# A change to a kernel

A Trainium2 kernel in raw Bass. Each change is traced through the code before it is run; then its result is given, and at the end why.

## The inputs

From the reference program:

~~~python
kernel_name = 'mk_flamingo_gated_d1_seqx_r4_84fd6c'
~~~

The reference program's inputs, by name, type and shape:

~~~text
x: float32 [4, 1024, 256]
ctx_768: float32 [4, 77, 192]
g_xattn: float32 [1]
g_ffn: float32 [1]
L0_xattn_ln1_g: float32 [256]
L0_xattn_ln1_b: float32 [256]
L0_xattn_ln2_g: float32 [192]
L0_xattn_ln2_b: float32 [192]
L0_xattn_Wq: float32 [256, 256]
L0_xattn_bq: float32 [256]
L0_xattn_Wk: float32 [192, 256]
L0_xattn_bk: float32 [256]
L0_xattn_Wv: float32 [192, 256]
L0_xattn_bv: float32 [256]
L0_xattn_Wo: float32 [256, 256]
L0_xattn_bo: float32 [256]
L0_ffn_gate_w: float32 [256, 8]
L0_ffn_gate_b: float32 [8]
L0_ffn_w1: float32 [8, 256, 1024]
L0_ffn_b1: float32 [8, 1024]
L0_ffn_w2: float32 [8, 1024, 256]
L0_ffn_b2: float32 [8, 256]
~~~

## The kernel

This version passes the check below. Parts that the changes do not touch are left out, as marked.

~~~python
import concourse.bass as bass
from concourse import mybir
from contextlib import ExitStack
def gated_attention_and_routed_experts(
    nc, x, ctx_768, g_xattn, g_ffn, ln1_g, ln1_b, ln2_g, ln2_b, Wq, bq, Wk, bk, Wv, bv, Wo, bo,
    gate_w, gate_b, w1, b1, w2, b2, out,
):
    F32, F16, I32, U32 = mybir.dt.float32, mybir.dt.float16, mybir.dt.int32, mybir.dt.uint32
    ALU = mybir.AluOpType
    ACT = mybir.ActivationFunctionType
    AX = mybir.AxisListType
    ds = bass.ds
    P = 128
    B, L, D = x.shape
    _, LC, DC = ctx_768.shape
    E, _, H = w1.shape
    KO = 2
    T = L // P
    NT = B * T
    ND = D // P
    NH = H // P
# ... lines 22 to 26 left out
    PS = HT * P
    S = (KO * B * L + E * (PS - 1)) // PS
    SP = HT * S + 2
# ... lines 30 to 35 stand in the diff
    U = 4
    LOOPS = (S - 3) // U
    HC = 512 // PS
    NHB = NH // HC
    assert ND == 2 and NBLK == 2 and B * L == 4096 and LC <= P and NC <= 512
    xrows = nc.dram_tensor("xrows", (B * L + P, XW), F32, kind="Internal").ap()
    sums = nc.dram_tensor("sums", (B * L + P, D), F32, kind="Internal").ap()
    with ExitStack() as ctx:
        def sb(name, shape, dt=F32):
            return ctx.enter_context(nc.sbuf_tensor(name, shape, dt))
        def sem(name):
            return ctx.enter_context(nc.semaphore(name))
        bank = [ctx.enter_context(nc.psum_tensor(f"bank{i}", [P, 512], F32)) for i in range(8)]
        w1h = sb("w1h", [P, E * ND * H], F16)
        w1l = sb("w1l", [P, E * ND * H], F16)
        w2h = sb("w2h", [P, E * NH * D], F16)
        w2l = sb("w2l", [P, E * NH * D], F16)
        RAW = ND * H + NH * D
        pool0 = sb("pool0", [P, 2 * RAW])
        raw = [pool0[:, i * RAW:(i + 1) * RAW] for i in range(2)]
# ... lines 56 to 75 left out
        ones = sb("ones", [P, P])
        ones16 = sb("ones16", [P, P], F16)
        zero16 = sb("zero16", [P, P], F16)
        before16 = sb("before16", [P, P], F16)
        iotaR = sb("iotaR", [P, P], F16)
        iotaJ = sb("iotaJ", [P, E * JE], F16)
        iota_e = sb("iota_e", [P, E])
# ... lines 83 to 93 left out
        tg = sb("tg", [P, 2])
# ... lines 95 to 99 left out
        gbr = sb("gbr", [P, E])
# ... lines 101 to 129 left out
        xb = [sb(f"xb{i}", [P, T, D]) for i in range(1)]
        xext = sb("xext", [P, T, XW])
        xhat = [xext[:, i, 0:D] for i in range(T)]
# ... lines 133 to 139 left out
        mv = sb("mv", [P, T, 2])
        vv = sb("vv", [P, T])
        rs = sb("rs", [P, T])
# ... lines 143 to 146 left out
        lg = sb("lg", [P, T, E])
        lgd = sb("lgd", [P, T, E])
        ex = sb("ex", [P, T, E])
        mx = sb("mx", [P, T, 8])
        ix = sb("ix", [P, T, 8], U32)
        ixf = sb("ixf", [P, KO, T])
        oh = sb("oh", [P, KO, T, E])
        msk = sb("msk", [P, T, E])
        msk16 = sb("msk16", [P, T, E], F16)
        gs = sb("gs", [P, T])
        gr = sb("gr", [P, T])
        ge = sb("ge", [P, T, E])
        macc = sb("macc", [P, E], F16)
        msum = sb("msum", [P, E])
        ohp = sb("ohp", [P, KO * T, E])
        lp = sb("lp", [P, KO * T])
        lpi = sb("lpi", [P, KO * T], I32)
        ri = sb("ri", [P, KO * T], I32)
        ji = sb("ji", [P, KO * T], I32)
        rf = sb("rf", [P, KO * T])
        jf = sb("jf", [P, KO * T])
# ... lines 168 to 174 stand in the diff
        bnd = sb("bnd", [P, 2])
        bnd2 = sb("bnd2", [P, 2], I32)
        sclr = sb("sclr", [P, 2])
        scl = sb("scl", [P, 2])
        gg = sb("gg", [P, 1])
        b1raw = sb("b1raw", [P, E * NH])
# ... lines 181 to 204 left out
        s_const = sem("s_const")
        s_zrow = sem("s_zrow")
        s_zst = sem("s_zst")
# ... lines 208 to 215 left out
        s_b1k = sem("s_b1k")
# ... lines 217 to 246 left out
        s_rs = sem("s_rs")
        s_nm = sem("s_nm")
        s_xhat = sem("s_xhat")
# ... lines 250 to 262 left out
        s_xn = sem("s_xn")
        s_t2 = sem("s_t2")
        s_xnT = sem("s_xnT")
        s_lg = sem("s_lg")
        s_lgb = sem("s_lgb")
        s_mx8 = sem("s_mx8")
        s_ix = sem("s_ix")
        s_ixf = sem("s_ixf")
        s_lgd = sem("s_lgd")
        s_ex = sem("s_ex")
        s_oh = sem("s_oh")
        s_msk = sem("s_msk")
        s_m16 = sem("s_m16")
        s_gs = sem("s_gs")
        s_gr = sem("s_gr")
        s_gtg = sem("s_gtg")
# ... lines 279 to 285 stand in the diff
        s_lpi = sem("s_lpi")
        s_ri = sem("s_ri")
        s_ji = sem("s_ji")
        s_rf = sem("s_rf")
        s_cf = sem("s_cf")
# ... lines 291 to 296 stand in the diff
        s_nrm = sem("s_nrm")
        s_nrmc = sem("s_nrmc")
        s_bnd = sem("s_bnd")
# ... lines 300 to 341 left out
        g_turn = sem("g_turn")
# ... lines 343 to 346 left out
        s_raw = [sem(f"s_raw{k}") for k in range(EB)]
        g_xg = [sem(f"g_xg{u}") for u in range(U)]
        def tile_tokens(ap, b):
            return ap[ds(b * L, L), :].rearrange("(p i) d -> p i d", p=P)
# ... lines 351 to 354 left out
        def some(count):
            return not (isinstance(count, int) and count <= 0)
# ... lines 357 to 360 left out
        def _(sp):
            def row(ap, n):
                return ap.rearrange("(a n) -> a n", a=1).to_broadcast([P, n])
            sp.dma_start(ctx_s[0:LC, :, :], ctx_768.rearrange("b l d -> l b d")).then_inc(s_ctx, 16)
            sp.dma_start(ln2r[:, 0, :], row(ln2_g, DC)).then_inc(s_ctx, 16)
            sp.dma_start(ln2r[:, 1, :], row(ln2_b, DC)).then_inc(s_ctx, 16)
            for j, g in enumerate((g_xattn, g_ffn)):
                sp.dma_start(gates_in[:, j:j + 1], row(g, 1)).then_inc(s_small, 16)
            sp.dma_start(bor, row(bo, D)).then_inc(s_small, 16)
            sp.dma_start(gbr[:], row(gate_b, E)).then_inc(s_small, 16)
            with nc.allow_non_contiguous_dma(reason="columns of small vectors"):
                for dst, src in ((ln1c[:, 0:ND], ln1_g), (ln1c[:, ND:2 * ND], ln1_b), (bqc[:], bq),
                                 (bkc[:], bk), (bvc[:], bv)):
                    sp.dma_start(dst, src.rearrange("(c p) -> p c", p=P)).then_inc(s_small, 16)
            for dst, src in ((Wk_s, Wk), (Wv_s, Wv)):
                sp.dma_start(dst[:, 0, :], src[0:P, :]).then_inc(s_w, 16)
                sp.dma_start(dst[0:DC2, 1, :], src[P:DC, :]).then_inc(s_w, 16)
            for dst, src in ((Wq_s, Wq), (Wo_s, Wo), (gw_s, gate_w)):
                sp.dma_start(dst[:], src.rearrange("(c p) n -> p c n", p=P)).then_inc(s_w, 16)
            sp.dma_start(b1row, b1.rearrange("e (c p) -> (e c) p", p=P)).then_inc(s_b1, 16)
            sp.dma_start(xb[0][:], tile_tokens(x_rows, 0)).then_inc(s_x, 16)
            def load_x(b):
                sp.dma_start(xb[0][:], tile_tokens(x_rows, b)).then_inc(s_x, 16)
            def load_expert(b, k):
                sp.dma_start(raw[k][:, 0:ND * H].rearrange("p (c h) -> p c h", c=ND),
                             w1_v[:, ds((b * EB + k) * ND, ND), :]).then_inc(s_raw[k], 16)
                sp.dma_start(raw[k][:, ND * H:].rearrange("p (c h) -> p c h", c=NH),
                             w2_v[:, ds((b * EB + k) * NH, NH), :]).then_inc(s_raw[k], 16)
                sp.dma_start(b2s[:, ds((b * EB + k) * D, D)],
                             b2[ds(b * EB + k, 1), :].to_broadcast([P, D])).then_inc(s_raw[k], 16)
            def store_x1(b):
# ... lines 392 to 399 stand in the diff
            load_expert(0, 0)
            load_expert(0, 1)
            def next_batch(b):
                store_x1(b)
# ... lines 404 to 412 stand in the diff
            with sp.Fori(1, B - 1) as b:
# ... lines 414 to 426 stand in the diff
            g.memset(xext[:, 0, :], 0.0).then_inc(s_zrow, 1)
            g.memset(ident[:], 0.0).then_inc(s_const, 1)
            g.memset(ones[:], 1.0).then_inc(s_const, 1)
            g.memset(incl[:], 1.0).then_inc(s_const, 1)
            g.memset(own_e[:], 1.0).then_inc(s_const, 1)
            g.memset(ones16[:], 1.0).then_inc(s_const, 1)
            g.memset(zero16[:], 0.0).then_inc(s_const, 1)
# ... lines 434 to 439 stand in the diff
                   allow_small_or_imprecise_dtypes=True).then_inc(s_const, 1)
            g.iota(iota_e[:], [[1, E]], base=0, channel_multiplier=0,
                   allow_small_or_imprecise_dtypes=True).then_inc(s_const, 1)
            g.iota(iota_s[:], [[1, SP]], base=0, channel_multiplier=0,
                   allow_small_or_imprecise_dtypes=True).then_inc(s_const, 1)
            hb_ = B // 2
            g.iota(tokv[:, 0:hb_ * T], [[L, hb_], [1, T]], base=-B * L // 2, channel_multiplier=T,
                   allow_small_or_imprecise_dtypes=True).then_inc(s_const, 1)
# ... lines 448 to 454 stand in the diff
                            pattern=[[1, P]], channel_multiplier=-1).then_inc(s_cst2, 1)
            g.affine_select(out=incl[:], in_=incl[:], compare_op=ALU.is_ge, fill=0.0, base=0,
                            pattern=[[1, E], [-1, E]], channel_multiplier=0).then_inc(s_cst2, 1)
# ... lines 458 to 461 left out
                            pattern=[[-P, NBLK], [JE, E]], channel_multiplier=-1).then_inc(s_cst3, 1)
            pool.wait_ge(s_mv2, 2)
            g.tensor_tensor(rs2[0:LC, :], rs2[0:LC, :], neghalf[0:LC, 0:B], ALU.pow).then_inc(s_rs2, 1)
# ... lines 465 to 474 stand in the diff
                    g.tensor_tensor(rs[:, lo:hi], vv[:, lo:hi], neghalf[:, lo:hi], ALU.pow).then_inc(s_rs3, 1)
                root(b, 1)
# ... lines 477 to 484 stand in the diff
                for h in range(HT):
                    g.tensor_copy(idx[u * HT + h][:], idx_tab[:, ds(s * HT + h, 1)]).then_inc(g_ix, 1)
                pool.wait_ge(g_ix, (s + 1) * HT)
                pool.sem_inc(g_turn)
                for h in range(HT):
                    g.indirect_dma_start(out=xg[u][:, h, :], out_offset=None, in_=xrows,
                                         in_offset=bass.IndirectOffsetOnAxis(ap=idx[u * HT + h][:, 0:1], axis=0)
                                         ).then_inc(g_xg[u], 16)
            def scatter(s, u):
                at = [idx_out[u % 2 * HT + h] for h in range(HT)]
                for h in range(HT):
                    g.tensor_copy(at[h][:], idx_tab[:, ds(s * HT + h, 1)]).then_inc(g_ix2, 1)
                pool.wait_ge(g_ix2, (s + 1) * HT)
                pool.wait_ge(g_y2, s + 1)
                for h in range(HT):
                    if some(s * HT + h):
                        pool.wait_ge(g_out, (s * HT + h) * 16)
                    pool.sem_inc(g_turn)
                    g.indirect_dma_start(out=sums, out_offset=bass.IndirectOffsetOnAxis(ap=at[h][:, 0:1], axis=0),
                                         in_=y2[u % 2][:, h, :], in_offset=None, compute_op=ALU.add).then_inc(g_out, 16)
            for s in range(U):
                gather(s, s)
            def step(s, u, i=None, last=False):
# ... lines 508 to 523 left out
        def _(act):
            a = nc.scalar
            act.wait_ge(s_small, 16 * 9)
            a.activation(tg[:], gates_in[:], ACT.Tanh).then_inc(s_tanh, 1)
# ... lines 528 to 537 left out
            a.copy(b1raw[:], bank[7][:, 0:E * NH]).then_inc(s_b1c, 1)
# ... lines 539 to 544 left out
            for c in range(ND):
                act.wait_ge(s_kq, c + 1)
# ... lines 547 to 569 stand in the diff
                    act.wait_ge(s_p2, b * T)
# ... lines 571 to 578 stand in the diff
                        act.wait_ge(s_sc, b * T + i - 1)
                    else:
                        if some(b * T):
                            act.wait_ge(s_lg, b * T)
# ... lines 583 to 604 stand in the diff
                if some(NHB * (s - 1)):
                    act.wait_ge(g_mm1, NHB * (s - 1))
                a.copy(xh[u % 2], bank[6 + u % 2][:, 0:ND * PS]).then_inc(g_xh, 1)
            def h_hi(s, u):
                for j in range(NHB):
                    act.wait_ge(g_hb, NHB * s + j + 1)
                    if some(s - 1):
                        act.wait_ge(g_mm2, s - 1)
                    a.activation(hh[u % 2][:, j * 512:(j + 1) * 512], hb[j], ACT.Relu).then_inc(g_hh, 1)
            def y_scale(s, u):
                act.wait_ge(g_y1, s + 1)
                act.wait_ge(g_q, s + 1)
                if some((s - 1) * HT * 16):
                    act.wait_ge(g_out, (s - 1) * HT * 16)
                for h in range(HT):
# ... lines 620 to 627 stand in the diff
                if not (isinstance(s, int) and s + 1 >= S):
                    h_hi(s + 1, u + 1)
# ... lines 630 to 640 left out
        def _(dve):
            v = nc.vector
            def first_norms(b):
                dve.wait_ge(s_x, (b + 1) * 16)
                for lo, hi in PARTS:
                    for i in range(lo, hi):
                        v.bn_stats(st[:, i, :], xb[0][:, i, :]).then_inc(s_st, 1)
                    dve.wait_ge(s_st, b * T + hi)
                    v.memset(tick[:], 0)
                    for i in range(lo, hi):
                        v.bn_aggr(mv[:, i, :], st[:, i, :]).then_inc(s_mv, 1)
                    dve.wait_ge(s_mv, b * T + hi)
                    v.tensor_scalar(vv[:, lo:hi], mv[:, lo:hi, 1], 1.0 + EPS, EPS * EPS, ALU.mult, ALU.add).then_inc(s_vv, 1)
# ... lines 654 to 656 left out
            dve.wait_ge(s_st2, B)
            for b in range(B):
# ... lines 659 to 665 stand in the diff
                v.tensor_scalar(ctx_s[0:LC, b, :], ctx_s[0:LC, b, :], mv2[0:LC, b, 0:1], rs2[0:LC, b:b + 1],
                                ALU.subtract, ALU.mult).then_inc(s_x2, 1)
            dve.wait_ge(s_x2, B)
            v.tensor_tensor(ctx_s[0:LC, :, :], ctx_s[0:LC, :, :],
                            ln2r[0:LC, 0:1, :].to_broadcast([LC, B, DC]), ALU.mult).then_inc(s_x2g, 1)
            dve.wait_ge(s_x2g, 1)
            v.tensor_tensor(ctx_s[0:LC, :, :], ctx_s[0:LC, :, :],
                            ln2r[0:LC, 1:2, :].to_broadcast([LC, B, DC]), ALU.add).then_inc(s_x2b, 1)
            v.tensor_copy(pnum[:], jpos_i[:]).then_inc(s_pn, 1)
            dve.wait_ge(s_pn, 1)
            v.tensor_scalar(empty[:], pnum[:], float(B * L // 2 + 1), None, ALU.add).then_inc(s_pn, 1)
# ... lines 677 to 681 left out
            v.tensor_tensor(uq[:], bank[7][:, 0:ND], bqc[:], ALU.add).then_inc(s_uc, 1)
            dve.wait_ge(s_b1c, 1)
            v.tensor_copy(b1s[:], b1raw[:]).then_inc(s_b1k, 1)
            first_norms(0)
            dve.wait_ge(s_tanh, 1)
            for b in range(B):
                dve.wait_ge(s_vo, b + 1)
                v.tensor_tensor(VO[0:LC, b * D:(b + 1) * D], bank[b % 2][0:LC, 0:D], bor[0:LC, :], ALU.add).then_inc(s_voc, 1)
            dve.wait_ge(s_voc, B)
            v.tensor_scalar(VO[0:LC, :], VO[0:LC, :], tg[0:LC, 0:1], None, ALU.mult).then_inc(s_vob, 1)
            def norms_of_expert(b, k):
                e = b * EB + k
                dve.wait_ge(s_nrm, e + 1)
# ... lines 695 to 697 left out
            def scales(b, k):
                e = b * EB + k
                dve.wait_ge(s_pow, e + 1)
                v.scalar_tensor_tensor(bnd[:, 0:1], nrm[:, 0:1], float(D) ** 0.5, nrm[:, 2:3], ALU.mult,
                                       ALU.add).then_inc(s_bnd, 1)
# ... lines 703 to 708 left out
                v.reciprocal(sclr[:], bnd2[:].bitcast(F32)).then_inc(s_sclr, 1)
# ... lines 710 to 712 left out
                v.tensor_scalar(scl[:, 0:1], sclr[:, 0:1], 2.0 ** 14, None, ALU.mult)
                v.tensor_scalar(scl[:, 1:2], sclr[:, 1:2], 2.0 ** 13, None, ALU.mult).then_inc(s_scl, 1)
            def lo_scales(b, k):
                e = b * EB + k
                dve.wait_ge(s_scl, e + 1)
                v.tensor_tensor(gg[:], scl[:, 0:1], scl[:, 1:2], ALU.mult).then_inc(s_gg, 1)
                v.tensor_scalar(b1s[:, ds(e * NH, NH)], b1s[:, ds(e * NH, NH)], scl[:, 0:1], None, ALU.mult).then_inc(s_b1e, 1)
                dve.wait_ge(s_gg, e + 1)
                v.reciprocal(inv[:, ds(e, 1)], gg[:]).then_inc(s_inve, 1)
                v.tensor_scalar(b2s[:, ds(e * D, D)], b2s[:, ds(e * D, D)], gg[:], None, ALU.mult).then_inc(s_b2e, 1)
            def lo_piece(b, k, n, pieces=T):
                e = b * EB + k
                j, m = divmod(n, pieces // 2)
                wh, wl, size = ((w1h, w1l, ND * H), (w2h, w2l, NH * D))[j]
                w = size // (pieces // 2)
                if m == 0:
                    dve.wait_ge(s_hi1, 2 * e + j + 1)
                ins = v.scalar_tensor_tensor(wl[:, ds(e * size + m * w, w)],
                                             raw[k][:, j * ND * H + m * w:j * ND * H + (m + 1) * w], scl[:, j:j + 1],
                                             wh[:, ds(e * size + m * w, w)], ALU.mult, ALU.subtract)
                if n == pieces - 1:
                    ins.then_inc(s_lo, 1)
            def lo_parts(b, k):
# ... lines 736 to 741 stand in the diff
                    v.tensor_tensor(ohp[:, k * T:(k + 1) * T, :], oh[:, k, :, :],
                                    bank[4][:, 128:128 + T * E].rearrange("p (t e) -> p t e", t=T), ALU.mult).then_inc(s_ohp, 1)
                dve.wait_ge(s_ohp, 2 * (b + 1))
                v.tensor_reduce(lp[:], ohp[:], AX.X, ALU.add).then_inc(s_lp, 1)
                v.tensor_reduce(msum[:], msk[:].rearrange("p t e -> p e t"), AX.X, ALU.add).then_inc(s_msum, 1)
# ... lines 747 to 749 left out
                v.tensor_tensor(macc[:], macc[:], msum[:], ALU.add).then_inc(s_macc, 1)
# ... lines 751 to 754 left out
                v.tensor_copy(rf[:], ri[:]).then_inc(s_rf, 1)
# ... lines 756 to 758 left out
                v.scalar_tensor_tensor(cf[:], ixf[:].rearrange("p k t -> p (k t)"), float(JE), jf[:], ALU.mult,
                                       ALU.add).then_inc(s_cf, 1)
                dve.wait_ge(s_cf, b + 1)
# ... lines 762 to 770 stand in the diff
            def residual(b, i):
                dve.wait_ge(s_o, b * T + i + 1)
                v.scalar_tensor_tensor(xb[0][:, i, :], bank[2 + i % 2][:, 0:D], rsum[:, i:i + 1], xb[0][:, i, :],
                                       ALU.mult, ALU.add).then_inc(s_x1, 1)
            def stats3(b, i):
                dve.wait_ge(s_x1, b * T + i + 1)
                v.bn_stats(st[:, i, :], xb[0][:, i, :]).then_inc(s_st3, 1)
                if i == PARTS[0][1] - 1:
                    variance3(b, 0)
            def variance3(b, f):
                lo, hi = PARTS[f]
                dve.wait_ge(s_st3, b * T + hi)
                v.memset(tick[:], 0)
                for i in range(lo, hi):
                    v.bn_aggr(mv[:, i, :], st[:, i, :]).then_inc(s_mv3, 1)
                dve.wait_ge(s_mv3, b * T + hi)
# ... lines 787 to 813 stand in the diff
                dve.wait_ge(s_pr, (b + 1) * T)
                v.reciprocal(rsum[:], psum_p[:]).then_inc(s_rsum, 1)
# ... lines 816 to 831 left out
                for i in range(T):
                    for f, (lo, hi) in enumerate(PARTS):
                        if i == lo:
                            dve.wait_ge(s_rs3, NPT * b + f + 1)
                    v.tensor_scalar(xext[:, i, 0:D], xb[0][:, i, :], mv[:, i, 0:1], rs[:, i:i + 1], ALU.subtract,
                                    ALU.mult).then_inc(s_xn, 1)
# ... lines 838 to 880 stand in the diff
            dve.wait_ge(s_cnt, 1)
            v.tensor_scalar(ntf[:], bank[5][:, 0:E], float(PS - 1), None, ALU.add).then_inc(s_r1, 1)
# ... lines 883 to 890 left out
            v.tensor_tensor(cum, incl[:], ntf[:].rearrange("p (a e) -> p a e", a=1).to_broadcast([P, E, E]),
                            ALU.mult).then_inc(s_r2, 1)
            dve.wait_ge(s_r2, 1)
            v.tensor_reduce(endf[:], cum, AX.X, ALU.add).then_inc(s_r3, 1)
            dve.wait_ge(s_r3, 1)
            v.tensor_tensor(begf[:], endf[:], ntf[:], ALU.subtract).then_inc(s_r4, 1)
            dve.wait_ge(s_r4, 1)
            dve.wait_ge(s_cst3, 1)
            for j, src in enumerate((begf, ntf)):
                v.tensor_tensor(pick[:, j, :, :], own_e[:], src[:].rearrange("p (a e) -> p a e", a=1).to_broadcast(
                    [P, NBLK, E]), ALU.mult).then_inc(s_r5, 1)
            dve.wait_ge(s_r5, 2)
            v.tensor_reduce(picked[:], pick, AX.X, ALU.add).then_inc(s_r6, 1)
            dve.wait_ge(s_r6, 1)
            v.tensor_scalar(tgt[:], picked[:, 0, :], jpos[:, 0:1], None, ALU.add).then_inc(s_r7, 1)
            v.tensor_scalar(bad[:], picked[:, 1, :], jpos[:, 0:1], 1000.0, ALU.is_le, ALU.mult).then_inc(s_r7, 1)
            dve.wait_ge(s_r7, 2)
            v.tensor_tensor(tgv[:], tgt[:], bad[:], ALU.add).then_inc(s_r8, 1)
# ... lines 909 to 937 left out
            def x_lo(s, u, i=None):
                e = dve.value_load(eid[0:1, ds(s * HT, 1)], min_val=0, max_val=E - 1)
                if some(s - 3):
                    dve.wait_ge(g_y2, s - 3)
                dve.wait_ge(g_xg[u % U], (turn_of(s, u, i) + 1) * HT * 16)
                v.tensor_tensor(q[u % U][:], xg[u % U][:, :, ds(e + D, 1)].rearrange("p h a -> p (h a)"),
                                inv[:, ds(e, 1)].to_broadcast([P, HT]), ALU.mult).then_inc(g_q, 1)
                dve.wait_ge(g_xh, s + 1)
                v.tensor_tensor(xl[u % 2], bank[6 + u % 2][:, 0:ND * PS], xh[u % 2], ALU.subtract).then_inc(g_xl, 1)
            def h_parts(s, u, first=False):
                e = dve.value_load(eid[0:1, ds(s * HT, 1)], min_val=0, max_val=E - 1)
                pb = u % 2
                for j in range(NHB):
# ... lines 951 to 953 left out
                    v.tensor_tensor(hb[j].rearrange("p (c t) -> p c t", c=HC),
                                    bank[j][:, :].rearrange("p (c t) -> p c t", c=HC),
                                    b1s[:, ds(e * NH + HC * j, HC)].rearrange("p (c a) -> p c a", a=1).to_broadcast([P, HC, PS]),
                                    ALU.add).then_inc(g_hb, 1)
                for j in range(NHB):
                    dve.wait_ge(g_hh, NHB * s + j + 1)
                    v.scalar_tensor_tensor(hl[pb][:, j * 512:(j + 1) * 512], hb[j], 0.0, hh[pb][:, j * 512:(j + 1) * 512],
                                           ALU.max, ALU.subtract).then_inc(g_hl, 1)
            def y_sum(s, u, i=None):
                e = dve.value_load(eid[0:1, ds(s * HT, 1)], min_val=0, max_val=E - 1)
                if some(s - 1):
                    dve.wait_ge(g_y2, s - 1)
                dve.wait_ge(g_mm2, s + 1)
                v.tensor_tensor(y1[u % 2], bank[4 + u % 2][:, :].rearrange("p (h d) -> p h d", h=HT),
# ... lines 968 to 975 stand in the diff
                if not (isinstance(s, int) and s + 1 >= S):
                    h_parts(s + 1, u + 1)
# ... lines 978 to 986 left out
        def _(pe):
# ... lines 988 to 1006 left out
            t.transpose(bank[7][:, 0:E * NH], b1row, ident[0:E * NH, 0:E * NH]).then_inc(s_b1T, 1)
# ... lines 1008 to 1037 left out
            pe.wait_ge(s_kqc, ND)
            def norms(b, k):
                e = b * EB + k
# ... lines 1041 to 1053 stand in the diff
                    pe.wait_ge(ready, b * T + i + 1)
                    if some(b * T + i - 1 if i >= 2 else b * T):
                        pe.wait_ge(free, b * T + i - 1 if i >= 2 else b * T)
                    for c in range(ND):
                        mm = t.transpose(bank[i % 2][:, c * P:(c + 1) * P], src[:, c * P:(c + 1) * P], ident[:])
                    mm.then_inc(done, 1)
                def scores(i):
# ... lines 1061 to 1063 left out
                    else:
                        if some(b * T):
                            pe.wait_ge(s_x1, b * T)
                    o = bank[2 + i % 2][:, 0:LC]
                    for c in range(ND):
                        t.matmul(o, xT[i % 2][:, c, :], KQ[c][:, ds(b * LC, LC)], start=c == 0, stop=False)
                    t.matmul(o, ones[0:1, :], cst[0:1, ds(b * LC, LC)], start=False, stop=True).then_inc(s_sc, 1)
                if some(b * T):
                    pe.wait_ge(s_xnT, b * T)
# ... lines 1073 to 1080 stand in the diff
                norms(b, 0)
                def attend(i):
                    pe.wait_ge(s_prT, b * T + i + 1)
# ... lines 1084 to 1087 left out
                    t.matmul(bank[2 + i % 2][:, 0:D], prT[i % 2][0:LC, :], VO[0:LC, ds(b * D, D)], start=True,
# ... lines 1089 to 1099 left out
                def logits(i):
                    pe.wait_ge(s_xnT, b * T + i + 1)
                    if i == 0:
                        if some(2 * b):
# ... lines 1104 to 1107 left out
                    mm.then_inc(s_lg, 1)
                pe.wait_ge(s_prT, (b + 1) * T)
                for i in range(T):
                    turn(xext[:, i, :], i, s_xn, s_t2, s_xnT)
# ... lines 1112 to 1130 stand in the diff
                mm = t.matmul(bank[6 + k][:, 0:P], zero16[:], zero16[:], start=False, stop=True)
            mm.then_inc(s_ltt, 1)
            pe.wait_ge(s_macc, B)
            t.matmul(bank[5][:, 0:E], ones16[:], macc[:], start=True, stop=True).then_inc(s_cnt, 1)
# ... lines 1135 to 1141 left out
            def turn_rows(s, u, i=None):
                pe.wait_ge(g_xg[u % U], (turn_of(s, u, i) + 1) * HT * 16)
                if some(s - 1):
                    pe.wait_ge(g_xl, s - 1)
                for c in range(ND):
                    for h in range(HT):
                        mm = t.transpose(bank[6 + u % 2][:, c * PS + h * P:c * PS + (h + 1) * P],
                                         xg[u % U][:, h, c * P:(c + 1) * P], ident[:])
                mm.then_inc(g_T, 1)
            def expert_of(s):
                return pe.value_load(eid[0:1, ds(s * HT, 1)], min_val=0, max_val=E - 1)
            def hidden(s, u, e):
                pb = u % 2
                pe.wait_ge(g_xl, s + 1)
                for j in range(NHB):
                    if some(NHB * (s - 1) + j + 1):
                        pe.wait_ge(g_hb, NHB * (s - 1) + j + 1)
                    for c2 in range(HC):
                        c = HC * j + c2
                        o = bank[j][:, c2 * PS:(c2 + 1) * PS]
                        for dc in range(ND):
                            at = ds(e * (ND * H) + (dc * H + c * P), P)
# ... lines 1164 to 1166 left out
                            mm = t.matmul(o, w1l[:, at], xh[pb][:, xs], start=False, stop=dc == ND - 1)
                    mm.then_inc(g_mm1, 1)
            def output(s, u, e):
                pb = u % 2
                if some(s - 1):
                    pe.wait_ge(g_y1, s - 1)
                pe.wait_ge(g_hl, NHB * (s + 1))
                for h in range(HT):
                    o = bank[4 + pb][:, h * D:(h + 1) * D]
                    for c in range(NH):
                        at = ds(e * (NH * D) + c * D, D)
                        hs = slice(c * PS + h * P, c * PS + (h + 1) * P)
                        t.matmul(o, hh[pb][:, hs], w2h[:, at], start=c == 0, stop=False)
                        t.matmul(o, hh[pb][:, hs], w2l[:, at], start=False, stop=False)
# ... lines 1181 to 1188 stand in the diff
                after = None
                if not (isinstance(s, int) and s + 1 >= S):
                    after = expert_of(s + 1)
# ... lines 1192 to 1226 left out
~~~

## The check

Each version is built for the chip and then run in the instruction-level simulator with its race detector on. The run must end, and the outputs must be finite and agree with the reference within bounds. A version can fail by a data race, a semaphore race, a deadlock, NaN or inf, wrong values, a read of memory that it has not written, or a refusal by the build. The simulator fills memory that was never written with NaN and refuses most reads of bytes that still belong to an earlier tile.

## Change 1, to the kernel above

~~~diff
--- before.py
+++ after.py
@@ -30,6 +30,8 @@
     XW = D + E
     PARTS = ((0, T // 2), (T // 2, T))
     NPT = len(PARTS)
+    LAG = 3
+    HOTS = [range(3 * i, KO * T if i == T - LAG - 1 else 3 * i + 3) for i in range(T - LAG)]
     EPS = 1e-5
     SCALE = float(Wq.shape[1]) ** -0.5
     EB = E // B
@@ -168,7 +170,7 @@
         cf = sb("cf", [P, KO * T])
         Roh = [sb(f"Roh{i}", [P, P], F16) for i in range(2)]
         Joh = [sb(f"Joh{i}", [P, E * JE], F16) for i in range(2)]
-        ssq = sb("ssq", [P, 4])
+        ssq = sb("ssq", [P, 6])
         tick = sb("tick", [P, 1])
         bsq = sb("bsq", [P, NH])
         nrm = sb("nrm", [P, 3])
@@ -279,7 +281,8 @@
         s_ge = sem("s_ge")
         s_gx = sem("s_gx")
         s_outd = sem("s_outd")
-        s_xrd = sem("s_xrd")
+        s_xrx = sem("s_xrx")
+        s_xrg = sem("s_xrg")
         s_pos = sem("s_pos")
         s_ohp = sem("s_ohp")
         s_lp = sem("s_lp")
@@ -291,6 +294,7 @@
         s_msum = sem("s_msum")
         s_macc = sem("s_macc")
         s_R = sem("s_R")
+        s_J = sem("s_J")
         s_inv = sem("s_inv")
         s_ltt = sem("s_ltt")
         s_ssq = sem("s_ssq")
@@ -392,8 +396,11 @@
                 sp.wait_ge(s_x1, (b + 1) * T)
                 sp.dma_start(tile_tokens(sums, b), xb[0][:]).then_inc(s_outd, 16)
             def store_rows(b):
+                sp.wait_ge(s_xn, (b + 1) * T)
+                sp.dma_start(tile_tokens(xrows, b)[:, :, 0:D], xext[:, :, 0:D]).then_inc(s_xrx, 16)
+            def store_gates(b):
                 sp.wait_ge(s_gx, b + 1)
-                sp.dma_start(tile_tokens(xrows, b), xext[:]).then_inc(s_xrd, 16)
+                sp.dma_start(tile_tokens(xrows, b)[:, :, D:XW], xext[:, :, D:XW]).then_inc(s_xrg, 16)
             sp.wait_ge(s_zrow, 1)
             sp.dma_start(xrows[B * L:B * L + P, :], xext[:, 0, :]).then_inc(s_zst, 16)
             sp.dma_start(sums[B * L:B * L + P, :], xext[:, 0, 0:D]).then_inc(s_zst, 16)
@@ -404,9 +411,10 @@
                 sp.wait_ge(s_outd, (b + 1) * 16)
                 sp.wait_ge(s_xn, (b + 1) * T)
                 load_x(b + 1)
+                store_rows(b)
                 sp.wait_ge(s_lo, 2 * b + 1)
                 load_expert(b + 1, 0)
-                store_rows(b)
+                store_gates(b)
                 sp.wait_ge(s_lo, 2 * b + 2)
                 load_expert(b + 1, 1)
             next_batch(0)
@@ -414,13 +422,15 @@
                 next_batch(b)
             store_x1(B - 1)
             store_rows(B - 1)
+            store_gates(B - 1)
             sp.wait_ge(g_out, S * HT * 16)
             for b in range(B):
                 sp.dma_start(out_rows[b * L:(b + 1) * L, :].rearrange("(p r) d -> p (r d)", p=P),
                              sums[b * L:(b + 1) * L, :].rearrange("(p r) d -> p (r d)", p=P)).then_inc(s_final, 16)
             sp.wait_ge(s_final, B * 16)
             sp.wait_ge(s_outd, B * 16)
-            sp.wait_ge(s_xrd, B * 16)
+            sp.wait_ge(s_xrx, B * 16)
+            sp.wait_ge(s_xrg, B * 16)
         @block.gpsimd
         def _(pool):
             g = nc.gpsimd
@@ -434,6 +444,7 @@
             g.memset(neghalf[:], -0.5).then_inc(s_const, 1)
             g.memset(half[:], 0.5).then_inc(s_const, 1)
             g.memset(macc[:], 0.0).then_inc(s_const, 1)
+            g.memset(ssq[:], 0.0).then_inc(s_const, 1)
             g.iota(iotaR[:], [[1, P]], base=0, channel_multiplier=0,
                    allow_small_or_imprecise_dtypes=True).then_inc(s_const, 1)
             g.iota(iotaJ[:], [[1, E * JE]], base=0, channel_multiplier=0,
@@ -448,7 +459,7 @@
             g.iota(tokv[:, hb_ * T:], [[L, hb_], [1, T]], base=1, channel_multiplier=T,
                    allow_small_or_imprecise_dtypes=True).then_inc(s_const, 1)
             g.iota(jpos_i[:], [[0, 1]], base=0, channel_multiplier=1).then_inc(s_const, 1)
-            pool.wait_ge(s_const, 16)
+            pool.wait_ge(s_const, 17)
             g.affine_select(out=ident[:], in_=ident[:], compare_op=ALU.not_equal, fill=1.0, base=0,
                             pattern=[[-1, P]], channel_multiplier=1).then_inc(s_cst2, 1)
             g.affine_select(out=before16[:], in_=ones16[:], compare_op=ALU.is_ge, fill=0.0, base=-1,
@@ -465,10 +476,29 @@
             def root(b, k):
                 pool.wait_ge(s_nrmc, b * EB + k + 1)
                 g.tensor_tensor(nrm[:], nrm[:], half[:, 0:1].to_broadcast([P, 3]), ALU.pow).then_inc(s_pow, 1)
+            def place_hots(b):
+                pool.wait_ge(s_cf, b + 1)
+                for n in range(KO * T):
+                    if n >= 2:
+                        pool.wait_ge(s_inv, b * KO * T + n - 1)
+                    if n != 1:
+                        pool.sem_inc(g_turn)
+                    g.tensor_scalar(Roh[n % 2][:], iotaR[:], rf[:, n:n + 1], None, ALU.is_equal).then_inc(s_R, 1)
             def norms(b):
                 for f, (lo, hi) in enumerate(PARTS):
                     pool.wait_ge(s_vv, NPT * b + f + 1)
                     g.tensor_tensor(rs[:, lo:hi], vv[:, lo:hi], neghalf[:, lo:hi], ALU.pow).then_inc(s_rs, 1)
+                    if f == 0:
+                        pool.wait_ge(s_zst, 32)
+                        if some(b * 16):
+                            pool.wait_ge(s_xrx, b * 16)
+                    pool.wait_ge(s_rs, NPT * b + f + 1)
+                    pool.sem_inc(g_turn)
+                    for i in range(lo, hi):
+                        g.tensor_scalar(xhat[i], xb[0][:, i, :], mv[:, i, 0:1], rs[:, i:i + 1], ALU.subtract,
+                                        ALU.mult).then_inc(s_xhat, 1)
+                if not isinstance(b, int):
+                    place_hots(b - 1)
                 root(b, 0)
                 for f, (lo, hi) in enumerate(PARTS):
                     pool.wait_ge(s_vv3, NPT * b + f + 1)
@@ -477,8 +507,10 @@
             norms(0)
             with pool.Fori(1, B) as b:
                 norms(b)
+            place_hots(B - 1)
             pool.wait_ge(s_idx, 1)
-            pool.wait_ge(s_xrd, B * 16)
+            pool.wait_ge(s_xrx, B * 16)
+            pool.wait_ge(s_xrg, B * 16)
             pool.wait_ge(s_outd, B * 16)
             pool.wait_ge(s_zst, 32)
             def gather(s, u):
@@ -547,23 +579,30 @@
                 a.activation(KQ[c][:], bank[4 + c][:, 0:NC], ACT.Copy, scale=ln1s[:, c:c + 1]).then_inc(s_kqc, 1)
             act.wait_ge(s_cp, 1)
             a.mul(cst[:], bank[6][0:1, 0:NC], SCALE).then_inc(s_cc, 1)
-            def squares(b, k):
-                act.wait_ge(s_raw[k], (b + 1) * 48)
-                if some(b * EB + k):
-                    act.wait_ge(s_nrm, b * EB + k)
-                if k == 0:
-                    act.wait_ge(s_b1k, 1)
-                for j, junk in enumerate((w1l, w2l)):
-                    src = raw[k][:, j * ND * H:(j + 1) * ND * H]
-                    a.activation(junk[:, ds((b * EB + k) * ND * H, ND * H)], src, ACT.Square, accum_out=ssq[:, j:j + 1])
-                a.activation(bsq[:], b1raw[:, ds((b * EB + k) * NH, NH)], ACT.Square,
-                             accum_out=ssq[:, 2:3]).then_inc(s_ssq, 1)
+            def squares(b, k, part):
+                e = b * EB + k
+                if part == 0:
+                    act.wait_ge(s_raw[k], (b + 1) * 48)
+                    if some(e):
+                        act.wait_ge(s_nrm, e)
+                    if k == 0:
+                        act.wait_ge(s_b1k, 1)
+                j, m = part % 2, part // 2
+                n = ND * H // 2
+                a.activation((w1l, w2l)[j][:, ds(e * 2 * n + m * n, n)],
+                                   raw[k][:, (2 * j + m) * n:(2 * j + m + 1) * n], ACT.Square,
+                                   accum_out=ssq[:, 3 * m + j:3 * m + j + 1])
+                if part == 3:
+                    a.activation(bsq[:], b1raw[:, ds(e * NH, NH)], ACT.Square, accum_out=ssq[:, 2:3]).then_inc(s_ssq, 1)
             def hi_parts(b, k):
                 act.wait_ge(s_scl, b * EB + k + 1)
                 a.activation(w1h[:, ds((b * EB + k) * ND * H, ND * H)], raw[k][:, 0:ND * H], ACT.Copy,
                              scale=scl[:, 0:1]).then_inc(s_hi1, 1)
                 a.activation(w2h[:, ds((b * EB + k) * NH * D, NH * D)], raw[k][:, ND * H:], ACT.Copy,
                              scale=scl[:, 1:2]).then_inc(s_hi1, 1)
+            def gate_exp(b):
+                act.wait_ge(s_lgd, b + 1)
+                a.activation(ex[:], lgd[:], ACT.Exp).then_inc(s_ex, 1)
             def softmax_exp(b, i):
                 act.wait_ge(s_nm, b * T + i + 1)
                 if some(b * T):
@@ -571,8 +610,7 @@
                 a.activation(pr[i], bank[2 + i % 2][:, 0:LC], ACT.Exp, bias=nms[:, i:i + 1],
                              accum_out=psum_p[:, i:i + 1]).then_inc(s_pr, 1)
             def batch(b):
-                if not isinstance(b, int):
-                    squares(b, 0)
+                last = None if isinstance(b, int) else b - 1
                 for i in range(T):
                     act.wait_ge(s_t1, b * T + i + 1)
                     if i >= 2:
@@ -583,22 +621,28 @@
                     a.copy(xT[i % 2][:], bank[i % 2][:, 0:ND * P].rearrange("p (c t) -> p c t", c=ND)).then_inc(s_xT, 1)
                     if i >= 2:
                         softmax_exp(b, i - 2)
+                    if last is not None:
+                        if i == 1:
+                            gate_exp(last)
+                        if i in (2, 3, 4, 5):
+                            squares(b, 0, i - 2)
                 softmax_exp(b, T - 2)
                 softmax_exp(b, T - 1)
                 hi_parts(b, 0)
-                squares(b, 1)
+                for part in range(4):
+                    squares(b, 1, part)
                 for i in range(T):
                     act.wait_ge(s_t2, b * T + i + 1)
                     if i >= 2:
                         act.wait_ge(s_lg, b * T + i - 1)
                     a.copy(xT[i % 2][:], bank[i % 2][:, 0:ND * P].rearrange("p (c t) -> p c t", c=ND)).then_inc(s_xnT, 1)
-                act.wait_ge(s_lgd, b + 1)
-                a.activation(ex[:], lgd[:], ACT.Exp).then_inc(s_ex, 1)
                 hi_parts(b, 1)
-            squares(0, 0)
+            for part in range(4):
+                squares(0, 0, part)
             batch(0)
             with act.Fori(1, B) as b:
                 batch(b)
+            gate_exp(B - 1)
             act.wait_ge(s_lo, 2 * B)
             def x_hi(s, u):
                 act.wait_ge(g_T, s + 1)
@@ -620,8 +664,8 @@
                     ins = a.activation(y2[u % 2][:, h, :], y1[u % 2][:, h, :], ACT.Copy, scale=q[u % U][:, h:h + 1])
                 ins.then_inc(g_y2, 1)
             x_hi(0, 0)
+            x_hi(1, 1)
             h_hi(0, 0)
-            x_hi(1, 1)
             def step(s, u, i=None):
                 if not (isinstance(s, int) and s + 2 >= S):
                     x_hi(s + 2, u)
@@ -659,7 +703,7 @@
                 ins = v.bn_aggr(mv2[0:LC, b, :], st2[0:LC, b, :])
             ins.then_inc(s_mv2, 1)
             dve.wait_ge(s_mv2, 1)
-            dve.wait_ge(s_const, 16)
+            dve.wait_ge(s_const, 17)
             v.tensor_scalar(rs2[0:LC, :], mv2[0:LC, :, 1], EPS, None, ALU.add).then_inc(s_mv2, 1)
             dve.wait_ge(s_rs2, 1)
             for b in range(B):
@@ -736,6 +780,44 @@
                 lo_scales(b, k)
                 for n in range(2):
                     lo_piece(b, k, n, 2)
+            def choices(b):
+                dve.wait_ge(s_lg, (b + 1) * T)
+                v.tensor_tensor(lg[:], bank[4][:, 0:T * E].rearrange("p (t e) -> p t e", t=T),
+                                gbr[:].rearrange("p (a e) -> p a e", a=1).to_broadcast([P, T, E]), ALU.add).then_inc(s_lgb, 1)
+                dve.wait_ge(s_lgb, b + 1)
+                v.memset(tick[:], 0)
+                for i in range(T):
+                    v.max(mx[:, i, :], lg[:, i, :]).then_inc(s_mx8, 1)
+                dve.wait_ge(s_mx8, (b + 1) * T)
+                v.memset(tick[:], 0)
+                for i in range(T):
+                    v.max_index(ix[:, i, :], mx[:, i, :], lg[:, i, :]).then_inc(s_ix, 1)
+                v.tensor_tensor(lgd[:], lg[:], mx[:, :, 0:1].to_broadcast([P, T, E]), ALU.subtract).then_inc(s_lgd, 1)
+                dve.wait_ge(s_ix, (b + 1) * T)
+                v.tensor_copy(ixf[:].rearrange("p k t -> p t k"), ix[:, :, 0:KO]).then_inc(s_ixf, 1)
+                dve.wait_ge(s_ixf, b + 1)
+                for k in range(KO):
+                    v.tensor_tensor(oh[:, k, :, :], iota_e[:].rearrange("p (a e) -> p a e", a=1).to_broadcast([P, T, E]),
+                                    ixf[:, k, :].rearrange("p (t a) -> p t a", a=1).to_broadcast([P, T, E]),
+                                    ALU.is_equal).then_inc(s_oh, 1)
+                dve.wait_ge(s_oh, 2 * (b + 1))
+                v.tensor_tensor(msk[:], oh[:, 0, :, :], oh[:, 1, :, :], ALU.add).then_inc(s_msk, 1)
+                dve.wait_ge(s_msk, b + 1)
+                v.tensor_copy(msk16[:], msk[:]).then_inc(s_m16, 1)
+            def gates(b):
+                dve.wait_ge(s_ex, b + 1)
+                v.tensor_reduce(gs[:], ex[:], AX.X, ALU.add).then_inc(s_gs, 1)
+                v.tensor_tensor(ge[:], ex[:], msk[:], ALU.mult).then_inc(s_ge, 1)
+                dve.wait_ge(s_gs, b + 1)
+                v.reciprocal(gr[:], gs[:]).then_inc(s_gr, 1)
+                dve.wait_ge(s_gr, b + 1)
+                v.tensor_scalar(gr[:], gr[:], tg[:, 1:2], None, ALU.mult).then_inc(s_gtg, 1)
+                dve.wait_ge(s_gtg, b + 1)
+                dve.wait_ge(s_ge, b + 1)
+                if some(b * 16):
+                    dve.wait_ge(s_xrg, b * 16)
+                v.tensor_tensor(xext[:, :, D:XW], ge[:], gr[:].rearrange("p (t a) -> p t a", a=1).to_broadcast([P, T, E]),
+                                ALU.mult).then_inc(s_gx, 1)
             def places(b):
                 dve.wait_ge(s_pos, b + 1)
                 for k in range(KO):
@@ -762,9 +844,8 @@
             def one_hots(b, n):
                 if n >= 2:
                     dve.wait_ge(s_inv, b * KO * T + n - 1)
-                v.tensor_scalar(Roh[n % 2][:], iotaR[:], rf[:, n:n + 1], None, ALU.is_equal)
                 v.tensor_scalar(Joh[n % 2][:], iotaJ[:], cf[:, n:n + 1], tokv[:, ds(b * T + n % T, 1)],
-                                ALU.is_equal, ALU.mult).then_inc(s_R, 1)
+                                ALU.is_equal, ALU.mult).then_inc(s_J, 1)
             def row_max(b, i):
                 dve.wait_ge(s_sc, b * T + i + 1)
                 v.tensor_reduce(nms[:, i:i + 1], bank[2 + i % 2][:, 0:LC], AX.X, ALU.max, negate=True).then_inc(s_nm, 1)
@@ -787,27 +868,25 @@
                 v.tensor_scalar(vv[:, lo:hi], mv[:, lo:hi, 1], EPS, None, ALU.add).then_inc(s_vv3, 1)
             def batch(b):
                 last = None if isinstance(b, int) else b - 1
-                if last is not None:
+                if last is None:
+                    for i in range(2, T):
+                        row_max(b, i - 2)
+                else:
                     first_norms(b)
+                    choices(last)
+                    gates(last)
+                    row_max(b, 0)
                     places(last)
+                    row_max(b, 1)
                     lo_scales(last, 1)
-                for i in range(T):
-                    if i == 0:
-                        dve.wait_ge(s_zst, 32)
-                        if some(b * 16):
-                            dve.wait_ge(s_xrd, b * 16)
-                    for f, (lo, hi) in enumerate(PARTS):
-                        if i == lo:
-                            dve.wait_ge(s_rs, NPT * b + f + 1)
-                    v.tensor_scalar(xhat[i], xb[0][:, i, :], mv[:, i, 0:1], rs[:, i:i + 1], ALU.subtract,
-                                    ALU.mult).then_inc(s_xhat, 1)
-                    if last is not None:
-                        one_hots(last, 2 * i)
-                        one_hots(last, 2 * i + 1)
-                    if i >= 2:
-                        row_max(b, i - 2)
-                    if last is not None:
-                        lo_piece(last, 1, i)
+                    for i in range(LAG, T):
+                        for n in HOTS[i - LAG]:
+                            one_hots(last, n)
+                        if i > LAG:
+                            row_max(b, i - 2)
+                        lo_piece(last, 1, i - LAG)
+                    for n in range(T - LAG, T):
+                        lo_piece(last, 1, n)
                 row_max(b, T - 2)
                 row_max(b, T - 1)
                 norms_of_expert(b, 0)
@@ -838,43 +917,11 @@
                 norms_of_expert(b, 1)
                 lo_parts(b, 0)
                 scales(b, 1)
-                dve.wait_ge(s_lg, (b + 1) * T)
-                v.tensor_tensor(lg[:], bank[4][:, 0:T * E].rearrange("p (t e) -> p t e", t=T),
-                                gbr[:].rearrange("p (a e) -> p a e", a=1).to_broadcast([P, T, E]), ALU.add).then_inc(s_lgb, 1)
-                dve.wait_ge(s_lgb, b + 1)
-                v.memset(tick[:], 0)
-                for i in range(T):
-                    v.max(mx[:, i, :], lg[:, i, :]).then_inc(s_mx8, 1)
-                dve.wait_ge(s_mx8, (b + 1) * T)
-                v.memset(tick[:], 0)
-                for i in range(T):
-                    v.max_index(ix[:, i, :], mx[:, i, :], lg[:, i, :]).then_inc(s_ix, 1)
-                v.tensor_tensor(lgd[:], lg[:], mx[:, :, 0:1].to_broadcast([P, T, E]), ALU.subtract).then_inc(s_lgd, 1)
-                dve.wait_ge(s_ix, (b + 1) * T)
-                v.tensor_copy(ixf[:].rearrange("p k t -> p t k"), ix[:, :, 0:KO]).then_inc(s_ixf, 1)
-                dve.wait_ge(s_ixf, b + 1)
-                for k in range(KO):
-                    v.tensor_tensor(oh[:, k, :, :], iota_e[:].rearrange("p (a e) -> p a e", a=1).to_broadcast([P, T, E]),
-                                    ixf[:, k, :].rearrange("p (t a) -> p t a", a=1).to_broadcast([P, T, E]),
-                                    ALU.is_equal).then_inc(s_oh, 1)
-                dve.wait_ge(s_oh, 2 * (b + 1))
-                v.tensor_tensor(msk[:], oh[:, 0, :, :], oh[:, 1, :, :], ALU.add).then_inc(s_msk, 1)
-                dve.wait_ge(s_msk, b + 1)
-                v.tensor_copy(msk16[:], msk[:]).then_inc(s_m16, 1)
-                dve.wait_ge(s_ex, b + 1)
-                v.tensor_reduce(gs[:], ex[:], AX.X, ALU.add).then_inc(s_gs, 1)
-                v.tensor_tensor(ge[:], ex[:], msk[:], ALU.mult).then_inc(s_ge, 1)
-                dve.wait_ge(s_gs, b + 1)
-                v.reciprocal(gr[:], gs[:]).then_inc(s_gr, 1)
-                dve.wait_ge(s_gr, b + 1)
-                v.tensor_scalar(gr[:], gr[:], tg[:, 1:2], None, ALU.mult).then_inc(s_gtg, 1)
-                dve.wait_ge(s_gtg, b + 1)
-                dve.wait_ge(s_ge, b + 1)
-                v.tensor_tensor(xext[:, :, D:XW], ge[:], gr[:].rearrange("p (t a) -> p t a", a=1).to_broadcast([P, T, E]),
-                                ALU.mult).then_inc(s_gx, 1)
             batch(0)
             with dve.Fori(1, B) as b:
                 batch(b)
+            choices(B - 1)
+            gates(B - 1)
             places(B - 1)
             for n in range(KO * T):
                 one_hots(B - 1, n)
@@ -968,8 +1015,8 @@
                                 b2s[:, ds(e * D, D)].rearrange("p (a d) -> p a d", a=1).to_broadcast([P, HT, D]),
                                 ALU.add).then_inc(g_y1, 1)
             x_lo(0, 0)
+            x_lo(1, 1)
             h_parts(0, 0, first=True)
-            x_lo(1, 1)
             def step(s, u, i=None):
                 if not (isinstance(s, int) and s + 2 >= S):
                     x_lo(s + 2, u + 2, i)
@@ -1041,13 +1088,26 @@
                 pe.wait_ge(s_ssq, e + 1)
                 if some(e):
                     pe.wait_ge(s_nrmc, e)
-                t.matmul(bank[5][:, 0:3], ones[:], ssq[:, 0:3], start=True, stop=True).then_inc(s_nrm, 1)
+                t.matmul(bank[5][:, 0:3], ones[:], ssq[:, 0:3], start=True, stop=False)
+                t.matmul(bank[5][:, 0:3], ones[:], ssq[:, 3:6], start=False, stop=True).then_inc(s_nrm, 1)
             def invert(b, n):
                 pe.wait_ge(s_R, b * KO * T + n + 1)
+                pe.wait_ge(s_J, b * KO * T + n + 1)
                 for k in range(NBLK):
                     mm = t.matmul(bank[6 + k][:, 0:P], Joh[n % 2][:, k * P:(k + 1) * P], Roh[n % 2][:], start=False,
                                   stop=False)
                 mm.then_inc(s_inv, 1)
+            def positions(b):
+                pe.wait_ge(s_m16, b + 1)
+                pe.wait_ge(s_lgb, b + 1)
+                if some(b):
+                    pe.wait_ge(s_macc, b)
+                pos = bank[4][:, 128:128 + T * E].rearrange("p (t e) -> p t e", t=T)
+                t.matmul(pos, before16[:], msk16[:], start=True, stop=False)
+                for j in range(1, T):
+                    t.matmul(pos[:, j:T, :], ones16[:], msk16[:, 0:T - j, :], start=False, stop=False)
+                t.matmul(pos, ones16[:], macc[:].rearrange("p (a e) -> p a e", a=1).to_broadcast([P, T, E]),
+                         start=False, stop=True).then_inc(s_pos, 1)
             def batch(b):
                 last = None if isinstance(b, int) else b - 1
                 def turn(src, i, ready, done, free):
@@ -1073,8 +1133,11 @@
                 for i in range(T):
                     turn(xhat[i], i, s_xhat, s_t1, s_xT)
                     if last is not None:
-                        invert(last, 2 * i)
-                        invert(last, 2 * i + 1)
+                        if i == 2:
+                            positions(last)
+                        if i >= LAG:
+                            for n in HOTS[i - LAG]:
+                                invert(last, n)
                     if i >= 1:
                         scores(i - 1)
                 scores(T - 1)
@@ -1112,19 +1175,10 @@
                     if i >= 1:
                         logits(i - 1)
                 logits(T - 1)
-                pe.wait_ge(s_m16, b + 1)
-                pe.wait_ge(s_lgb, b + 1)
-                if some(b):
-                    pe.wait_ge(s_macc, b)
-                pos = bank[4][:, 128:128 + T * E].rearrange("p (t e) -> p t e", t=T)
-                t.matmul(pos, before16[:], msk16[:], start=True, stop=False)
-                for j in range(1, T):
-                    t.matmul(pos[:, j:T, :], ones16[:], msk16[:, 0:T - j, :], start=False, stop=False)
-                t.matmul(pos, ones16[:], macc[:].rearrange("p (a e) -> p a e", a=1).to_broadcast([P, T, E]),
-                         start=False, stop=True).then_inc(s_pos, 1)
             batch(0)
             with pe.Fori(1, B) as b:
                 batch(b)
+            positions(B - 1)
             for n in range(KO * T):
                 invert(B - 1, n)
             for k in range(NBLK):
@@ -1181,8 +1235,8 @@
                         mm = t.matmul(o, hl[pb][:, hs], w2h[:, at], start=False, stop=c == NH - 1)
                 mm.then_inc(g_mm2, 1)
             turn_rows(0, 0)
+            turn_rows(1, 1)
             hidden(0, 0, expert_of(0))
-            turn_rows(1, 1)
             def step(s, u, e, i=None):
                 if not (isinstance(s, int) and s + 2 >= S):
                     turn_rows(s + 2, u + 2, i)
~~~

### Trace

1. The diff, hunk by hunk.
 - Constants `LAG`, `HOTS`; `ssq` grows from 4 to 6 columns; `s_xrd` splits into `s_xrx` and `s_xrg`; `s_J` is new.
 - SP: `store_rows` writes columns 0:D after `s_xn`; `store_gates` writes D:XW after `s_gx`; the final waits match.
 - Pool: a memset of `ssq`; the `s_const` waits go to 17; the `xhat` writes and the `Roh` writes arrive here.
 - ACT: `squares` in four parts; `gate_exp` moves into the next batch.
 - DVE: `choices` and `gates` move into the next batch; the `xhat` and `Roh` writes leave; the loop is rebuilt.
 - PE: `norms` sums two matmuls in bank 5; `invert` waits on both semaphores; `positions` moves to i = 2 of the next batch.
 - Expert phase: `x_hi(1,1)`, `x_lo(1,1)` and `turn_rows(1,1)` move one place earlier.

2. `HOTS`. The four square parts at i = 2..5 fit T = 8, which with B*L = 4096 gives L = 1024 and B = 4. The ranges are 0-2, 3-5, 6-8, 9-11 and 12-15, sixteen in all, equal to KO*T. DVE's i = 3..7 makes `lo_piece` 0..4, then 5..7, so all eight are made. `row_max` runs 0, 1, then 2..5 at i = 4..7, then 6, 7. Batch 0 runs 0..5, then 6, 7. Each is made once.

3. `s_const`. The memsets before were ident, ones, incl, own_e, ones16, zero16, neghalf, half and macc, nine. The iotas iotaR, iotaJ, iota_e, iota_s, tokv twice and jpos_i are seven. With `ssq` the total is 17, as both changed waits say.

4. `ssq`. Can ACT write before the memset? `squares(0,0,0)` waits `s_b1k`, incremented by DVE after `dve.wait_ge(s_const, 17)`, so the memset is ordered first. Parts 0..3 write columns 0, 1, 3, 4; bsq writes 2; column 5 keeps the memset zero. The matmuls over 0:3 and 3:6 therefore add two halves and a zero. The source slices (2j+m)*n, with 2n = ND*H = NH*D, cover raw once. Part 0 of expert e waits `s_nrm` >= e, so PE has read the older values. The values hold.

5. Deadlock in batch b. ACT at i = 1 waits `s_lgd` = b, from `choices(last)`, which needs only `s_lg` of the old batch. PE at i = 2 runs `positions(last)` on `s_m16`, also from `choices`. DVE reaches `places(last)` after `row_max(b,0)`, which needs scores(0), issued by PE at i = 1. `row_max(b,1)` needs scores(1), issued after positions. At i = 3, PE's `invert` 0..2 waits on Pool's `s_R` and DVE's `s_J`; Pool has issued its `xhat` writes already and gets `s_cf` from `places`. n = 2 on both needs `s_inv` of n = 0. At i = 4, `row_max(b,2)` needs scores(2), issued at PE's i = 3. No printed wait points backwards. `squares(b,0)` needs raw[0], loaded after `s_lo` = 2(b-1)+1, from `lo_parts(last,0)` of the old batch. No cycle shows.

6. Bank 4. `positions(last)` waits `s_lgb`, so DVE's read of columns 0:T*E is over. The next `logits` waits on something of value 2*b, whose line is left out; 2*b fits `s_ohp`. In any case `positions` uses the same PE queue, and batch b's t2 turns need `s_xn` of b, which DVE gives after its `places(last)` reads. That closes bank 4.

7. `Roh` on Pool. Is `rf` complete and later free? `s_cf` comes from the DVE chain after `rf`; the middle waits are left out. The next write of `rf` follows the next `s_pos`, issued by PE after all inverts of the earlier batch. All operands are SBUF, so Pool can reach them.

8. The `xhat` writes on Pool, forwards. They read `xb`, `mv` and `rs`. The next writers of `xb` and `mv` are `residual` and `variance3`, both behind `s_o`. PE issues attend after all turns, which wait all T of `s_xhat`. So these reads are finished.

9. The `xhat` writes on Pool, backwards. Who last used `xext[:, i, 0:D]`? In batch b-1 DVE wrote it (`s_xn`), SP stored it (`s_xrx`), and PE transposed it: `turn(xext[:, i, :], i, s_xn, s_t2, s_xnT)`. Pool waits `s_vv` = 2b+1, `s_zst` = 32, `s_xrx` = 16b and `s_rs`. The question is whether any of these implies the PE reads are over.
 - `s_xrx`: SP waits `s_xn` = bT, then the DMA completes. PE is not involved.
 - `s_vv`: DVE's `first_norms(b)` waits `s_x`; `load_x(b)` waited `s_outd` and `s_xn`. PE's t2 turns are not involved.

10. DVE's own queue before `first_norms(b)`. After the `s_xn` loop, batch b-1 now holds only `norms_of_expert(b,1)`, `lo_parts(b,0)` and `scales(b,1)`. The removed block began with `dve.wait_ge(s_lg, (b + 1) * T)`, and the old `xhat` writes came after it and after `places(last)` with `s_pos`. Either showed every t2 turn complete. Now `choices(last)` comes after `first_norms(b)`, so `s_vv` is incremented before that wait.

11. The remaining three calls. `norms_of_expert(b,1)` waits `s_nrm`. The PE loop runs from `turn(xext...)` straight into `logits(i-1)` and `logits(T-1)`, after which the old code had `positions`; so `norms(b,1)` cannot stand after the t2 turns. Its `s_ssq` comes from `squares(b,1)`, before ACT's t2 copies. `lo_parts(b,0)` waits `s_hi1` of the first expert, again before those copies. `scales(b,1)` waits `s_pow`, Pool's `root(b,1)`, fed by the same `s_nrmc`. A few inner lines of these helpers are left out; their shown roles are scale arithmetic.

12. With b = 1 in numbers: PE's last turn of batch 0 reads `xext[:, 7, 0:256]` after `s_xn` = 8 and `s_xnT` >= 6. Pool writes `xext[:, 7, :]` of batch 1 after `s_vv` = 4, `s_xrx` = 16 and `s_rs`. Nothing printed leads from `s_t2` = 8, `s_xnT` = 8 or `s_lg` = 8 to that write. The load and store take some microseconds, so values may well come out right, but that is time and not order. The Trainium skill says the engines are independent processors and that unsynced access to the same memory is a hazard.

13. The expert prologue. `turn_rows(1,1)`, `x_hi(1,1)` and `x_lo(1,1)` use bank 7 and slot 1, and their waits with s-1 = 0 vanish. All three engines take the same new order, so it closes. The gate writes to D:XW wait `s_xrg`, and the zero-row DMA ended before Pool's first `xhat`, which precedes them through PE.

14. Forecast: counts, values and wait cycles hold. The one fault found is the overwrite of `xext` by Pool against PE's transposes of the previous batch, unordered on every schedule even if the times rarely meet. A race report is expected first; a left-out wait in the scale helpers would be the main way to a pass.

Verdict before the run: it fails with a data race (chance of passing: 27 in 100).

### Result

The version failed with a data race.

~~~text
RaceCondition: Single-core race (core 0)
WRITE(xext) without proper synchronization with prior op READ(xext) which is PE instruction #102, but this WRITE is only synchronized with PE instructions through #101.
Prior Instruction I-3695 :  PE Matmult wait:S[s_xn]>=1 out=[dt.float32@bank0_set:[[512, 128], [1, 128]]] in=[dt.float32@ident_set:[[128, 128], [1, 128]], dt.float32@xext_set:[[2112, 128], [1, 128]]] start_tensor_calc=True stop_tensor_calc=True is_transpose=True tile_size=(128, 128) tile_position=(0, 0) 
Current Instruction I-283 :  PL TensorScalarPtr out=[dt.float32@xext_set:[[2112, 128], [1, 256]]] in=[dt.float32@xb0_set:[[2048, 128], [1, 256]], dt.float32@mv_set:[[16, 128], [1, 1]], dt.float32@rs_set:[[8, 128], [1, 1]]] op0=AluOpType.subtract reverse0=False op1=AluOpType.mult reverse1=False apply_transpose=False is_tensor_scalar_addr=False is_scalar_tensor_tensor=False is_tensor_tensor_scan=False negate_second_output=False  update:S[s_xhat]++1
~~~

## Trying a fix

Steps 9 to 12 found this: Pool's `xhat` write, I-283, is ordered only through PE #101, while PE #102 (I-3695) still reads `xext`. Pool lacks the wait on `s_t2` for the previous batch's turns before its first `xhat` write.

~~~diff
--- before.py
+++ after.py
@@ -493,4 +493,6 @@
                         if some(b * 16):
                             pool.wait_ge(s_xrx, b * 16)
+                        if some(b * T):
+                            pool.wait_ge(s_t2, b * T)
                     pool.wait_ge(s_rs, NPT * b + f + 1)
                     pool.sem_inc(g_turn)
~~~

At batch b, `s_t2` reaches b*T once every transpose of the earlier `xext` rows is complete, so all eight overwrites follow those reads. The earlier turns depend on no Pool work of batch b, so no cycle arises, and the next increments of `s_t2` come after the new `xhat` writes. The remaining risk is a second fault in the moved gates, places or square parts, some of whose waits are left out; their printed orders hold. Chance of passing: 85 in 100.

The patched version passed the check.

The pass confirms that the wait on `s_t2` closes the reported race and starts no deadlock; the patched version was not run on a chip. The patch cures the fault and keeps `xhat` on Pool. It gives up some possible overlap: no `xhat` write may start before all eight old turns end. A wait for `s_t2` to reach `(b - 1) * T + i + 1` before each tile's write would keep it; that form was not run. The other moved hunks were not tested alone.

## Why change 1 failed

The rule comes from the overview page of the Trainium skill: engines run independently, and unsynced access to the same memory is a real hazard. A chip could therefore transpose overwritten rows; how often was not measured.

Before the change DVE made this write, behind its own `s_lg` wait for all of the previous batch's logits, behind `s_pos`, and behind `s_xrd`, whose store followed `s_gx`. `s_t2` rises on each tile's last transpose, and by the TensorE page matmuls complete in program order.

The trace in hindsight. Step 10 decided it: the `s_lg` wait used to precede the `xhat` writes, and now `s_vv` is raised before it. Steps 9 and 12 listed Pool's waits and found no path from PE.

Step 12 is false in "Pool writes `xext[:, 7, :]`": `xhat[7]` is `xext[:, 7, 0:D]`, 256 of the 264 columns that the message's 2112 / 8 gives. It followed tile 7, while the checker stopped at tile 0, under the same missing order.

Step 6 guessed `s_ohp` for a left-out wait, then closed the point by `s_xn` without it. Steps 7 and 11 leaned on left-out lines of `places` and the scale helpers. The message settles step 11's doubt, since none of those lines ordered Pool behind the transpose. The pass of the patched version shows no deadlock or wrong value in the rest under the simulator.

To carry over. When a buffer's write moves to another engine and the waits ahead of it are split or postponed, list every reader of the previous round, PE transposes as well as the DMA store, and find the wait on the new writer's queue that covers each.
